# A change to a kernel

A Trainium2 kernel in raw Bass. Each change is traced through the code before it is run; then its result is given, and at the end why.

## The kernel

This version passes the check below. Parts that the changes do not touch are left out, as marked.

~~~python
from contextlib import ExitStack
import concourse.bass as bass
import numpy as np
from concourse import mybir
F32 = mybir.dt.float32
BF16 = mybir.dt.bfloat16
I32 = mybir.dt.int32
U32 = mybir.dt.uint32
ALU = mybir.AluOpType
ACT = mybir.ActivationFunctionType
X = mybir.AxisListType.X
RMAX = bass.bass_isa.ReduceOp.max
RADD = bass.bass_isa.ReduceOp.add
P = 128
T = 32
D = 192
C = 96
H = 12
DH = 16
G = 4
NG = T // G
N = G * P
TE, HE = 3, 64
LAT, HID = 128, 512
E, FF = 8, 768
# ... lines 26 to 29 left out
def per(g, n, k):
    return g * n + k
class Chain:
    def __init__(self, eng, sem):
        self.eng, self.sem, self.k = eng, sem, 0
    def step(self, ins):
        self.k += 1
        ins.then_inc(self.sem, 1)
        self.eng.wait_ge(self.sem, self.k)
    def clear(self):
        self.eng.sem_clear(self.sem)
        self.k = 0
# ... lines 42 to 44 left out
        return np.eye(P, dtype=np.float32)
# ... lines 46 to 73 left out
def tower(nc, a, out):
    with ExitStack() as ctx:
        def sb(name, shape, dt=F32):
            return ctx.enter_context(nc.sbuf_tensor(name, shape, dt))
        def sem(name):
            return ctx.enter_context(nc.semaphore(name))
        bank = [ctx.enter_context(nc.psum_tensor(f"bank{i}", [P, 512], F32)) for i in range(8)]
        resid = sb("resid", [P, T * D])
        R1 = sb("R1", [P, 12288])
        R2 = sb("R2", [P, 9216])
# ... lines 84 to 87 left out
        ident = sb("ident", [P, P])
# ... lines 89 to 92 left out
        mhalf = sb("mhalf", [P, 96])
# ... lines 94 to 98 left out
        WK = sb("WK", [P, 9984])
        used = [0]
        def work(n, dt=F32, fresh=False):
# ... lines 102 to 104 left out
            at = used[0]
# ... lines 106 to 117 left out
        sc = sb("sc", [P, 64])
# ... lines 119 to 139 left out
        def load(eng, dst, src, s=None):
# ... lines 141 to 148 left out
        def tiles(x):
            return x.rearrange("p (t d) -> p t d", d=D)
# ... lines 151 to 178 left out
        flat = fx[:, :, :].rearrange("p t d -> p (t d)")
# ... lines 180 to 184 left out
        amx = sb("amx", [P, 4])
# ... lines 186 to 203 left out
        def group(x, g, w):
# ... lines 205 to 559 left out
        def scalar_attn(act):
# ... lines 561 to 602 left out
            with act.Fori(0, NG) as g:
                act.wait_ge(e_oTp, per(g, 1, 1))
                nc.scalar.activation(xqT[0:C], bank[0][0:C, :].bitcast(BF16).rearrange("p (c n) -> p c n", c=2),
                                     ACT.Copy).then_inc(e_oT, 1)
# ... lines 607 to 610 left out
        class Region:
            def __init__(self, x, at=0):
                self.x, self.at = x, at
            def take(self, n):
                self.at += n
                assert self.at <= self.x.shape[1], self.at
                return self.x[:, self.at - n:self.at]
        def chunks2(x):
            return x.rearrange("p (c n) -> p c n", c=2)
        W = Region(R2)
# ... lines 621 to 624 left out
        fb_qk, fb_vg, fb_p, f_conv, f_convb, f_mask = W.take(4), W.take(VG), W.take(D), W.take(3), W.take(1), W.take(P)
        lw_comp, lw_cat, lw_proj = chunks2(W.take(2 * LAT)), W.take(3 * D + 4 * H + D), chunks2(W.take(2 * D))
# ... lines 627 to 632 stand in the diff
        mw_qk, mw_v, mw_o = chunks2(mw_qk_flat), chunks2(W.take(2 * D)), chunks2(W.take(2 * D))
        m_rb, m_rank = W.take(E), W.take(G * E)
        mb_v, mb_o, mb_qk = W.take(D), W.take(D), W.take(6)
# ... lines 636 to 644 stand in the diff
            for dst, src in pairs:
                sp.dma_start(dst, src, allow_slow_non_contiguous=True).then_inc(sm, 16)
# ... lines 647 to 690 left out
        for dst, name in ((x_ln2g, "L1_ffn_ln2_g"), (x_ln2b, "L1_ffn_ln2_b")):
            loads_m += [(dst[:, 0:1], column(name, 0, P)), (dst[0:HE, 1:2], column(name, P, HE)),
                        (dst[HE:P, 1:2], column(name, P, HE))]
        for o in range(6):
            for j in range(4):
                at = D * (o // 3) + DH * (4 * (o % 3) + j)
# ... lines 697 to 699 left out
        def sync_late(sp):
# ... lines 701 to 707 stand in the diff
        M = 2
        NM = M * P
        def alternate(*programs):
            live = list(programs)
            while live:
                for program in list(live):
                    if next(program, "end") == "end":
                        live.remove(program)
        def in_turns(eng, first, second, over=lambda: None):
# ... lines 717 to 720 left out
        def in_turns_apart(eng, first, second, over=lambda: None):
            p0, p1 = streams
            alternate(first(0, p0))
            over()
            with eng.Fori(0, NG - 1) as g:
                alternate(first(g, p1), second(g, p0))
                alternate(first(g + 1, p0), second(g, p1))
                over()
# ... lines 729 to 738 stand in the diff
            r = regions[0] if regions[0].at + n <= 9984 else regions[1]
            x = r.take(n)
            return x if t is None else x.rearrange("p (t d) -> p t d", t=t)
        for n, a in enumerate(streams):
            a.n, a.bank = n, bank[4 * n:4 * n + 4]
            a.sems = [sem(f"pair{n}_{i}") for i in range(36)]
# ... lines 745 to 759 left out
        def take_turned(a, b, dst, ready, scale=None, bias=None):
# ... lines 761 to 803 left out
        def roots(pool, a, f, at, n=M):
            pool.wait_ge(f.var, at)
            nc.gpsimd.tensor_tensor(a.rs[:, 0:n], a.ve[:, 0:n], mhalf[:, 0:n], ALU.pow).then_inc(f.root, 1)
        def chain_over(ch):
            ch.step(nc.vector.memset(amx[:, :], 0.0))
            ch.clear()
        def loop_ends(v):
            for a in streams:
                for s in a.sems:
                    v.sem_clear(s)
            nc.vector.memset(amx[:, :], 0.0).then_inc(s_loop, 1)
# ... lines 815 to 985 left out
        def scalar_f_2(act, g, a, f):
# ... lines 987 to 1000 left out
            for i in range(M):
# ... lines 1002 to 1004 left out
                nc.scalar.activation(a.y[half, 2, :], a.bank[2 * i + 1][half, P:2 * P], ACT.Copy).then_inc(f.y, 1)
        def vector_rest(v, ch):
# ... lines 1007 to 1009 left out
            nc.vector.memset(mhalf[:, :], -0.5).then_inc(s_pad, 1)
            v.wait_ge(s_pad, 1)
            nc.vector.memset(amx[:, :], 0.0).then_inc(s_loop, 1)
            v.wait_ge(s_loop, 1)
# ... lines 1014 to 1018 left out
        def pool_rest(pool):
            pool.wait_ge(s_loop, 1)
            in_turns_apart(pool, lambda g, a: pool_f_1(pool, g, a, f_signals(a)),
                           lambda g, a: pool_f_2(pool, g, a, f_signals(a)))
            pool.wait_ge(s_loop, 2)
            nc.gpsimd.memset(still[:, 0:1], 0.0)
            in_turns_apart(pool, lambda g, a: pool_l_1(pool, g, a, l_signals(a)),
# ... lines 1026 to 1033 stand in the diff
            pe.wait_ge(s_wf, 16 * len(loads_f + loads_l))
            in_turns_apart(pe, lambda g, a: tensor_f_1(pe, g, a, f_signals(a)),
                           lambda g, a: tensor_f_2(pe, g, a, f_signals(a)))
            pe.wait_ge(s_loop, 2)
            nc.tensor.transpose(bank[0][:, 0:P], ident[:, :], ident[:, :])
            in_turns_apart(pe, lambda g, a: tensor_l_1(pe, g, a, l_signals(a)),
                           lambda g, a: tensor_l_2(pe, g, a, l_signals(a)))
# ... lines 1041 to 1048 stand in the diff
            act.wait_ge(s_wf, 16 * len(loads_f + loads_l))
            in_turns_apart(act, lambda g, a: scalar_f_1(act, g, a, f_signals(a)),
                           lambda g, a: scalar_f_2(act, g, a, f_signals(a)))
            act.wait_ge(s_loop, 2)
            scalar_l_setup(act)
            in_turns_apart(act, lambda g, a: scalar_l_1(act, g, a, l_signals(a)),
# ... lines 1055 to 1063 stand in the diff
            a.lat = take(NM)
# ... lines 1065 to 1327 left out
        def scalar_l_1(act, g, a, f):
# ... lines 1329 to 1363 left out
            for i in range(M):
                act.wait_ge(f.oT_p, per(g, M, i + 1))
                nc.scalar.activation(a.ts[:, i, 0:3, :], a.bank[i][:, 0:384].rearrange("p (k n) -> p k n", k=3),
                                     ACT.Copy).then_inc(f.oT, 1)
# ... lines 1368 to 1381 left out
        regions = [Region(WK, begin[0]), Region(R1, begin[1])]
        for a in streams:
            a.m_qk = take(6 * NM, 6)
            a.m_va = take(M * H * 32).rearrange("p (t h n) -> p t h n", t=M, h=H)
# ... lines 1386 to 1401 stand in the diff
            for a in streams:
# ... lines 1403 to 1415 stand in the diff
            for j in range(4):
# ... lines 1417 to 1423 stand in the diff
            for i in range(M):
# ... lines 1425 to 1440 left out
            for i in range(M):
                ins = nc.vector.tensor_tensor(a.m_va[:, i, :, 0:DH], heads(a.bank[0][:, i * D:(i + 1) * D]), heads(mb_v),
# ... lines 1443 to 1451 stand in the diff
                v.wait_ge(f.top_p, per(g, M, i + 1))
                q = a.m_qk[:, 0:3, i * P:(i + 1) * P]
                nc.vector.tensor_tensor(q, a.bank[i][:, 0:384].rearrange("p (k n) -> p k n", k=3), q,
                                        ALU.add).then_inc(f.topped, 1)
            for i in range(M):
                v.wait_ge(f.pv_p, per(g, M, i + 1))
                ps = a.bank[2 + i][:, 0:384].rearrange("p (h n) -> p h n", n=32)
                ch.step(nc.vector.reciprocal(a.m_den[:, i, :], ps[:, :, DH]))
                nc.vector.tensor_tensor(heads(a.m_ao[:, i, :]), ps[:, :, 0:DH],
                                        a.m_den[:, i, :].unsqueeze(2).to_broadcast([P, H, DH]), ALU.mult).then_inc(f.out, 1)
            yield
            v.wait_ge(f.proj_p, per(g, 1, 1))
            ch.step(nc.vector.tensor_tensor(a.x, a.x, two(a, 2), ALU.add))
            variances(v, ch, a, f, a.x)
            nc.vector.tensor_tensor(tiles_of(g, a), tiles_of(g, a), a.x, ALU.add)
# ... lines 1467 to 1481 stand in the diff
                    sl = slice(32 * j, 32 * j + 32)
                    q, kk = a.m_qk[sl, k, i * P:(i + 1) * P], a.m_qk[sl, 3 + k, i * P:(i + 1) * P]
# ... lines 1484 to 1490 stand in the diff
            pe.wait_ge(f.xT, per(g, 1, 1))
            token_product(a, mw_v, 0, f.v_p)
            yield
            for o in range(6):
                mm = product(a, mw_qk, slice(o * P, (o + 1) * P), a.bank[1 + o // 2][:, (o % 2) * NM:(o % 2 + 1) * NM])
                if o % 2:
# ... lines 1497 to 1505 stand in the diff
            scores(pe, g, a, f, 1, f.scores, False)
            pe.wait_ge(f.rowmax, per(g, M, M))
            for i in range(M):
# ... lines 1509 to 1515 stand in the diff
            pe.wait_ge(f.exp, per(g, M, 1))
# ... lines 1517 to 1540 left out
            for i in range(M):
                for c in range(2):
# ... lines 1543 to 1549 stand in the diff
            for o in range(6):
                if o % 2 == 0:
                    act.wait_ge(f.qk_p, per(g, 3, o // 2 + 1))
                kw = {"scale": DH ** -0.5} if o < 3 else {}
                ins = nc.scalar.activation(a.m_qk[:, o, :], a.bank[1 + o // 2][:, (o % 2) * NM:(o % 2 + 1) * NM], ACT.Identity,
                                           bias=mb_qk[:, o:o + 1], **kw)
                if o % 2:
                    ins.then_inc(f.qk, 1)
        def exponentials(act, g, a, f, i):
            act.wait_ge(f.scoresT, per(g, M, i + 1))
# ... lines 1560 to 1566 stand in the diff
                act.wait_ge(f.oT_p, per(g, M, i + 1))
                nc.scalar.activation(a.m_e[:, i, 0, :], a.bank[i][:, 0:384], ACT.Copy).then_inc(f.oT, 1)
            act.wait_ge(f.T2_p, per(g, 1, 1))
# ... lines 1570 to 1579 stand in the diff
        NX = (2 * T * P + E * (NR - 1)) // NR
        B3 = 3
# ... lines 1582 to 1717 stand in the diff
                e = sp.value_load(x_exi[0:1, bass.ds(i, 1)], min_val=0, max_val=E - 1)
                one = bass.ds(e, 1)
                w1 = AP["L1_ffn_w1"][one]
                for dst, src in ((xw_1a[h], w1[:, 0:P, :].rearrange("a p n -> p (a n)")),
                                 (xw_1b[h][0:HE], w1[:, P:D, 0:PAIRS * P].rearrange("a p n -> p (a n)")),
                                 (xw_1b[h][HE:P], w1[:, P:D, PAIRS * P:FC * P].rearrange("a p n -> p (a n)")),
                                 (xw_2[h], AP["L1_ffn_w2"][one].rearrange("a (f p) n -> p (a f) n", f=FC)),
# ... lines 1725 to 1769 stand in the diff
                    pe.wait_ge(x_xT, per(g, B3, h + 1))
                    pe.wait_ge(x_w[h], per(g, 96, 96))
                    if h > 0 or not first:
                        pe.wait_ge(x_gelu, per(g, B3 * PAIRS, h * PAIRS))
                elif p == 2:
                    pe.wait_ge(x_gelu, per(g, B3 * PAIRS, h * PAIRS + 1))
# ... lines 1776 to 1784 left out
                mm.then_inc(x_up, 1)
            def down(g, h, p):
                pe.wait_ge(x_gelu, per(g, B3 * PAIRS, h * PAIRS + p + 1))
                if p == 0:
                    pe.wait_ge(x_out, per(g, B3, h + 1))
# ... lines 1790 to 1794 left out
                if p == PAIRS - 1:
                    mm.then_inc(x_dn, 1)
            def group_of(g, h, more, first=False):
# ... lines 1798 to 1802 left out
# ... lines 1803 to 1809 stand in the diff
            with pe.Fori(1, TURNS - 1) as g:
                for h in range(B3):
                    group_of(g, h, True)
# ... lines 1813 to 1820 stand in the diff
                    ins = nc.scalar.activation(x_T[h][:, c, :], bank[6][:, c * NR:(c + 1) * NR], ACT.Identity,
                                               scale=x_ln2g[:, c:c + 1], bias=x_ln2b[:, c:c + 1])
                ins.then_inc(x_xT, 1)
            def group_of(g, h, more):
                for p in range(PAIRS):
                    act.wait_ge(x_up, per(g, B3 * PAIRS, h * PAIRS + p + 1))
# ... lines 1827 to 1830 left out
                    ins.then_inc(x_gelu, 1)
# ... lines 1832 to 1841 left out
        def _(sp):
# ... lines 1843 to 1852 left out
            for c in range(2):
                for qk in range(2):
                    dst = wq32[0:C, c, 384 * qk:384 * qk + 384].rearrange("p (h s) -> p h s", s=32)[:, :, 0:DH]
                    src = AP["L0_attn_w_qkv"][C * c:C * c + C, D * qk:D * qk + D].rearrange("p (h s) -> p h s", s=DH)
                    load(sp, dst, src)
            for o in range(6):
                for j in range(4):
                    at = D * (o // 3) + DH * (4 * (o % 3) + j)
# ... lines 1861 to 1865 left out
        def _(v):
# ... lines 1867 to 1907 left out
        def _(pool):
            pool.wait_ge(s_idx, 1)
            for t in range(T):
                pool.indirect_dma_start(out=resid[:, t * D:(t + 1) * D], out_offset=None,
                                        in_=AP["L0_tok_emb_table"],
                                        in_offset=bass.IndirectOffsetOnAxis(ap=ids[:, t:t + 1].bitcast(U32), axis=0)
# ... lines 1914 to 1921 left out
        def _(pe):
            tensor_attn(pe)
        @block.scalar
        def _(act):
# ... lines 1926 to 1957 left out
~~~

## The check

Each version is built for the chip and then run in the instruction-level simulator with its race detector on. The run must end, and the outputs must be finite and agree with the reference within bounds. A version can fail by a data race, a semaphore race, a deadlock, NaN or inf, wrong values, a read of memory that it has not written, or a refusal by the build. The simulator fills memory that was never written with NaN and refuses most reads of bytes that still belong to an earlier tile.

## Change 1, to the kernel above

~~~diff
--- before.py
+++ after.py
@@ -627,6 +627,7 @@
         lw_1, lw_2 = chunks2(W.take(2 * HID)), chunks2(W.take(2 * HID))
         lw_3 = W.take(4 * D).rearrange("p (f n) -> p f n", f=4)
         l_lnw, l_fnw, l_memn, l_hd, l_temp = W.take(2), W.take(2), W.take(2), W.take(H), W.take(1)
+        l_at = W.at
         l_qkn, l_rot, l_cnt, l_tri = W.take(2 * DH), W.take(2 * DH), W.take(P + 1), W.take(P)
         W = Region(R3)
         mw_qk_flat = W.take(2 * 6 * P)
@@ -636,9 +637,10 @@
         m_ln1g, m_ln1b, m_ln2g, m_ln2b, mw_r = W.take(2), W.take(2), W.take(2), W.take(2), chunks2(W.take(2 * E))
         x_ln2g, x_ln2b = W.take(2), W.take(2)
         R3_used = W.at
-        x5_all = R2[:, 0:T * D]
-        zeros = sb("zeros", [P, D])
-        comb_all = sb("comb_all", [P, T * E])
+        WID = D + 2
+        zeros = sb("zeros", [P, WID])
+        Q = Region(sb("routing", [P, T + 2 * E + 2 + P]))
+        r_tok, r_base, r_run, r_dump, r_ones = Q.take(T), Q.take(E), Q.take(E), Q.take(2), Q.take(P)
         decay = sb("decay", [P, 4, 384])
         s_wf, s_wm, s_pad = [sem(n) for n in ("s_wf", "s_wm", "s_pad")]
         def load_rows(sp, sm, pairs):
@@ -701,7 +703,7 @@
             sp.wait_ge(s_att, 1)
             load_rows(sp, s_wf, loads_f + loads_l)
             sp.wait_ge(s_pad, 1)
-            sp.dma_start(xs.rearrange("(r p) d -> p r d", p=P), zeros[:, :].unsqueeze(1).to_broadcast([P, NX * NR // P, D])
+            sp.dma_start(xs.rearrange("(p r) d -> p r d", p=P), zeros[:, :].unsqueeze(1).to_broadcast([P, XR // P, WID])
                          ).then_inc(s_zero, 16)
             load_rows(sp, s_wm, loads_m)
             sync_x(sp)
@@ -729,10 +731,26 @@
             alternate(first(NG - 1, p1), second(NG - 1, p0))
             alternate(second(NG - 1, p1))
             over()
+        def in_turns_routed(eng, first, second, routed, over=lambda: None):
+            p0, p1 = streams
+            alternate(first(0, p0, False))
+            over()
+            alternate(first(0, p1, False), second(0, p0, False))
+            alternate(first(1, p0, True), second(0, p1, False))
+            over()
+            with eng.Fori(1, NG - 1) as g:
+                alternate(first(g, p1, True), second(g, p0, True))
+                alternate(first(g + 1, p0, True), second(g, p1, True))
+                over()
+            alternate(first(NG - 1, p1, True), second(NG - 1, p0, True))
+            alternate(routed(NG, p0), second(NG - 1, p1, True))
+            over()
+            alternate(routed(NG, p1))
+            over()
         class Own:
             pass
         streams = [Own(), Own()]
-        still = sb("still", [P, 4])
+        still = sb("still", [P, 5])
         s_loop = sem("s_loop")
         regions = [Region(WK), Region(R1)]
         def take(n, t=None):
@@ -1026,8 +1044,9 @@
                            lambda g, a: pool_l_2(pool, g, a, l_signals(a)))
             pool.wait_ge(s_loop, 4)
             nc.gpsimd.memset(still[:, 1:2], 0.0)
-            in_turns_apart(pool, lambda g, a: pool_m_1(pool, g, a, m_signals(a)),
-                           lambda g, a: pool_m_2(pool, g, a, m_signals(a)))
+            in_turns_routed(pool, lambda g, a, prev: pool_m_1(pool, g, a, m_signals(a), prev),
+                            lambda g, a, prev: pool_m_2(pool, g, a, m_signals(a), prev),
+                            lambda g, a: pool_routed(pool, g, a, m_signals(a)))
             pool_x(pool)
         def tensor_rest(pe):
             pe.wait_ge(s_loop, 1)
@@ -1041,8 +1060,9 @@
             pe.wait_ge(s_wm, 16 * len(loads_m))
             pe.wait_ge(s_loop, 4)
             nc.tensor.transpose(bank[0][:, 0:P], ident[:, :], ident[:, :])
-            in_turns_apart(pe, lambda g, a: tensor_m_1(pe, g, a, m_signals(a)),
-                           lambda g, a: tensor_m_2(pe, g, a, m_signals(a)))
+            in_turns_routed(pe, lambda g, a, prev: tensor_m_1(pe, g, a, m_signals(a), prev),
+                            lambda g, a, prev: tensor_m_2(pe, g, a, m_signals(a), prev),
+                            lambda g, a: tensor_routed(pe, g, a, m_signals(a)))
             tensor_x(pe)
         def scalar_rest(act):
             act.wait_ge(s_loop, 1)
@@ -1055,9 +1075,10 @@
                            lambda g, a: scalar_l_2(act, g, a, l_signals(a)))
             act.wait_ge(s_wm, 16 * len(loads_m))
             act.wait_ge(s_loop, 4)
-            nc.scalar.activation(still[:, 2:3], mhalf[:, 0:1], ACT.Copy)
-            in_turns_apart(act, lambda g, a: scalar_m_1(act, g, a, m_signals(a)),
-                           lambda g, a: scalar_m_2(act, g, a, m_signals(a)))
+            nc.scalar.activation(still[:, 4:5], mhalf[:, 0:1], ACT.Copy)
+            in_turns_routed(act, lambda g, a, prev: scalar_m_1(act, g, a, m_signals(a), prev),
+                            lambda g, a, prev: scalar_m_2(act, g, a, m_signals(a), prev),
+                            lambda g, a: scalar_routed(act, g, a, m_signals(a)))
             scalar_x(act)
         loop_memory()
         for a in streams:
@@ -1386,16 +1407,20 @@
             a.m_ao, a.m_top = take(M * D, M), take(M * 384, M)
             a.m_e = take(M * 4 * 384).rearrange("p (t j n) -> p t j n", t=M, j=4)
             a.m_den = take(M * H, M)
-        regions = [Region(WK)]
-        all_e = lambda n: take(n * T * E).rearrange("p (n t e) -> p n t e", n=n, e=E)
-        m_lg, m_eg, m_is, m_one = [all_e(1)[:, 0] for _ in range(4)]
-        m_top = take(T)
-        m_rl, m_re = sem("m_rl"), sem("m_re")
+        W = Region(R2)
+        for a in streams:
+            a.r_row = W.take(M * 2 * WID).rearrange("p (t n d) -> p t n d", t=M, n=2)
+            a.r_lg, a.r_eg, a.r_left, a.r_is, a.r_sel, a.r_run, a.r_dest = [W.take(M * E).rearrange("p (t e) -> p t e", t=M)
+                                                                         for _ in range(7)]
+            a.r_one = [W.take(M * E).rearrange("p (t e) -> p t e", t=M) for _ in range(2)]
+            a.r_max, a.r_top, a.r_at = W.take(M), [W.take(M) for _ in range(2)], W.take(2 * M).rearrange("p (n t) -> p n t", n=2)
+            a.r_ati = W.take(2 * M).bitcast(I32).rearrange("p (n t) -> p n t", n=2)
+        assert W.at <= l_at
         def m_signals(a):
             s = Own()
             s.var, s.root, s.x, s.xT_p, s.xT, s.qk_p, s.qk, s.v_p, s.v, s.scores, s.rowmax, s.top_p, s.topped, \
                 s.scoresT, s.exp, s.oT_p, s.oT, s.pv_p, s.out, s.T2_p, s.T2, s.proj_p, s.ffn_in, s.T3_p, s.T3, \
-                s.router_p = a.sems[0:26]
+                s.router_p, s.r_lg, s.r_eg, s.r_sel, s.r_pos_p, s.r_pos, s.r_dst = a.sems[0:32]
             return s
         def vector_m(v, ch):
             v.wait_ge(s_wm, 16 * len(loads_m))
@@ -1403,13 +1428,21 @@
                 ch.step(nc.vector.memset(a.m_va, 0.0))
                 nc.vector.memset(a.m_va[:, :, :, DH], 1.0)
                 nc.vector.memset(a.m_top, 0.0)
+            rank1 = l_cnt[:, P:P + 1]
+            nc.vector.memset(r_run, 0.0)
+            nc.vector.memset(r_ones, 1.0)
+            nc.vector.tensor_scalar(r_base, l_cnt[:, 0:E], float(T * P), -float(T * P) - 1.0, ALU.mult, ALU.add)
+            nc.vector.tensor_scalar(r_tok, l_cnt[:, 0:T], float(P), -float(P) - 1.0, ALU.mult, ALU.add)
+            ch.step(nc.vector.tensor_scalar(r_dump, l_cnt[:, 0:2], float(P), float(T * P - P - 1), ALU.mult, ALU.add))
+            nc.vector.tensor_scalar(r_tok, r_tok, rank1, None, ALU.add)
+            nc.vector.tensor_scalar(r_dump, r_dump, rank1, None, ALU.add)
             ch.step(nc.vector.tensor_scalar(mb_qk[:, 0:3], mb_qk[:, 0:3], DH ** -0.5, None, ALU.mult))
             nc.vector.memset(amx[:, :], 0.0).then_inc(s_loop, 1)
             v.wait_ge(s_loop, 4)
             ch.clear()
-            in_turns_apart(v, lambda g, a: vector_m_1(v, ch, g, a, m_signals(a)),
-                           lambda g, a: vector_m_2(v, ch, g, a, m_signals(a)), lambda: chain_over(ch))
-            loop_ends(v)
+            in_turns_routed(v, lambda g, a, prev: vector_m_1(v, ch, g, a, m_signals(a), prev),
+                            lambda g, a, prev: vector_m_2(v, ch, g, a, m_signals(a), prev),
+                            lambda g, a: vector_routed(v, ch, g, a, m_signals(a)), lambda: chain_over(ch))
         def row_tops(v, g, a, f, i):
             v.wait_ge(f.scores, per(g, M, i + 1))
             top = a.m_top[:, i, :].rearrange("p (k j s) -> p k j s", k=3, j=4)
@@ -1417,7 +1450,7 @@
                 ins = nc.vector.tensor_reduce(top[:, :, j, DH], a.bank[j][:, 0:384].rearrange("p (k n) -> p k n", k=3), X,
                                               ALU.max, negate=True)
             ins.then_inc(f.rowmax, 1)
-        def vector_m_1(v, ch, g, a, f):
+        def vector_m_1(v, ch, g, a, f, prev):
             for i in range(M):
                 ins = nc.vector.bn_stats(a.st[:, i, :], tiles_of(g, a)[:, i, :])
             ch.step(ins)
@@ -1443,9 +1476,13 @@
                                               ALU.add)
             ins.then_inc(f.v, 1)
             ch.step(nc.vector.tensor_tensor(a.x, a.x, wide(mb_o), ALU.add))
-            yield
+            if prev:
+                picked(v, ch, g, a, f)
+            yield
+            if prev:
+                placed(v, ch, g, a, f)
             row_tops(v, g, a, f, 0)
-        def vector_m_2(v, ch, g, a, f):
+        def vector_m_2(v, ch, g, a, f, prev):
             row_tops(v, g, a, f, 1)
             yield
             for i in range(M):
@@ -1467,15 +1504,74 @@
             normalised(v, a, f, a.x, a.xr, per(g, 2, 2)).then_inc(f.ffn_in, 1)
             yield
             v.wait_ge(f.router_p, per(g, 1, 1))
-            ch.step(nc.vector.tensor_tensor(
-                comb_all[:, bass.ds((g * 2 + a.n) * (M * E), M * E)].rearrange("p (t e) -> p t e", t=M),
-                a.bank[0][:, 0:M * E].rearrange("p (t e) -> p t e", t=M), m_rb.unsqueeze(1).to_broadcast([P, M, E]), ALU.add))
-        def pool_m_1(pool, g, a, f):
+            ch.step(nc.vector.tensor_tensor(a.r_lg, a.bank[0][:, 0:M * E].rearrange("p (t e) -> p t e", t=M),
+                                            m_rb.unsqueeze(1).to_broadcast([P, M, E]), ALU.add))
+            ch.step(nc.vector.tensor_reduce(a.r_max, a.r_lg, X, ALU.max))
+            nc.vector.tensor_tensor(a.r_lg, a.r_lg, over_e8(a.r_max), ALU.subtract).then_inc(f.r_lg, 1)
+        def over_e8(x):
+            return x.unsqueeze(2).to_broadcast([P, M, E])
+        def picked(v, ch, g, a, f):
+            v.wait_ge(f.r_eg, per(g, 1, 0))
+            left = a.r_eg
+            for n in range(2):
+                one = a.r_one[n]
+                ch.step(nc.vector.tensor_reduce(a.r_top[n], left, X, ALU.max))
+                ch.step(nc.vector.tensor_tensor(a.r_is, left, over_e8(a.r_top[n]), ALU.is_ge))
+                ch.step(nc.vector.tensor_tensor(a.r_is, a.r_is, m_rank[:, 0:E].unsqueeze(1).to_broadcast([P, M, E]), ALU.mult))
+                ch.step(nc.vector.tensor_reduce(a.r_max, a.r_is, X, ALU.max))
+                ch.step(nc.vector.tensor_tensor(one, a.r_is, over_e8(a.r_max), ALU.is_equal))
+                if n == 0:
+                    ch.step(nc.vector.scalar_tensor_tensor(out=a.r_left, in0=one, scalar=-2.0, in1=a.r_eg, op0=ALU.mult,
+                                                           op1=ALU.add))
+                    left = a.r_left
+            nc.vector.tensor_copy(a.r_run[:, 0, :], r_run)
+            ch.step(nc.vector.tensor_tensor(a.r_sel, a.r_one[0], a.r_one[1], ALU.add))
+            ch.step(nc.vector.tensor_tensor(a.r_run[:, 1, :], r_run, a.r_sel[:, 0, :], ALU.add))
+            nc.vector.tensor_tensor(r_run, a.r_run[:, 1, :], a.r_sel[:, 1, :], ALU.add).then_inc(f.r_sel, 1)
+        def placed(v, ch, g, a, f):
+            nc.vector.tensor_tensor(a.r_max, a.r_top[0], a.r_top[1], ALU.add).then_inc(f.r_sel, 1)
+            v.wait_ge(f.r_sel, per(g, 2, 0))
+            ch.step(nc.vector.reciprocal(a.r_max, a.r_max))
+            for n in range(2):
+                nc.vector.tensor_tensor(a.r_row[:, :, n, 1], a.r_top[n], a.r_max, ALU.mult)
+            nc.vector.tensor_copy(a.r_row[:, :, :, 0],
+                                  r_tok[:, bass.ds((g * 2 + (a.n - 2)) * M, M)].unsqueeze(2).to_broadcast([P, M, 2]))
+            v.wait_ge(f.r_pos_p, per(g, 1, 0))
+            nc.vector.tensor_tensor(a.r_dest, a.bank[0][:, 384:384 + M * E].rearrange("p (t e) -> p t e", t=M),
+                                    r_base.unsqueeze(1).to_broadcast([P, M, E]), ALU.add).then_inc(f.r_pos, 1)
+            v.wait_ge(f.r_pos, per(g, 1, 0))
+            for n in range(2):
+                ch.step(nc.vector.tensor_tensor(a.r_is, a.r_dest, a.r_one[n], ALU.mult))
+                ch.step(nc.vector.tensor_reduce(a.r_at[:, n], a.r_is, X, ALU.add))
+            nc.vector.tensor_copy(a.r_ati, a.r_at).then_inc(f.r_dst, 1)
+        def vector_routed(v, ch, g, a, f):
+            picked(v, ch, g, a, f)
+            placed(v, ch, g, a, f)
+            yield
+        def pool_m_1(pool, g, a, f, prev):
             roots(pool, a, f, per(g, 2, 1), 2 * M)
             yield
-        def pool_m_2(pool, g, a, f):
+            if prev:
+                send(pool, g, a, f)
+        def pool_m_2(pool, g, a, f, prev):
+            if prev:
+                pool.wait_ge(x_sc[a.n], per(g, 80, 0))
             roots(pool, a, f, per(g, 2, 2))
             yield
+        def pool_routed(pool, g, a, f):
+            send(pool, g, a, f)
+            yield
+        def send(pool, g, a, f):
+            pool.wait_ge(f.r_dst, per(g, 1, 0))
+            nc.gpsimd.tensor_tensor(still[:, 2 + a.n:3 + a.n], mhalf[:, 0:1], mhalf[:, 0:1], ALU.add)
+            for i in range(M):
+                for n in range(2):
+                    pool.indirect_dma_start(out=xs, out_offset=bass.IndirectOffsetOnAxis(
+                        ap=a.r_ati[:, n, i:i + 1].bitcast(U32), axis=0), in_=a.r_row[:, i, n, :], in_offset=None
+                    ).then_inc(x_sc[a.n], 16)
+            pair = g * 2 + (a.n - 2)
+            pool.dma_start(acc[bass.ds(pair * (M * P), M * P), :].rearrange("(t p) d -> p t d", p=P),
+                           tiles(resid[:, bass.ds(pair * (M * D), M * D)])).then_inc(x_sc[a.n], 16)
         def scores(pe, g, a, f, i, done, turned):
             for k in range(3):
                 for j in range(4):
@@ -1484,7 +1580,7 @@
                     x, y = (kk, q) if turned else (q, kk)
                     mm = nc.tensor.matmul(a.bank[j][:, k * P:(k + 1) * P], x, y, start=True, stop=True)
             mm.then_inc(done, 1)
-        def tensor_m_1(pe, g, a, f):
+        def tensor_m_1(pe, g, a, f, prev):
             pe.wait_ge(f.x, per(g, 1, 1))
             turn(a, a.xr, 0, f.xT_p)
             yield
@@ -1497,9 +1593,13 @@
                     mm.then_inc(f.qk_p, 1)
                 if o == 1:
                     yield
+            if prev:
+                positions(pe, g, a, f)
             yield
             pe.wait_ge(f.qk, per(g, 3, 3))
             pe.wait_ge(f.v, per(g, 1, 1))
+            if prev:
+                pe.wait_ge(f.r_pos, per(g, 1, 0))
             scores(pe, g, a, f, 0, f.scores, False)
             yield
             pe.wait_ge(f.rowmax, per(g, M, 1))
@@ -1509,7 +1609,7 @@
                 for k in range(3):
                     mm = nc.tensor.transpose(a.bank[i][:, k * P:(k + 1) * P], a.m_top[:, i, k * P:(k + 1) * P], ident[:, :])
                 mm.then_inc(f.top_p, 1)
-        def tensor_m_2(pe, g, a, f):
+        def tensor_m_2(pe, g, a, f, prev):
             pe.wait_ge(f.topped, per(g, M, M))
             scores(pe, g, a, f, 0, f.scoresT, True)
             yield
@@ -1543,7 +1643,15 @@
                     mm = nc.tensor.matmul(a.bank[0][:, i * E:(i + 1) * E], a.xT[0:C, c, i * P:(i + 1) * P], mw_r[0:C, c, :],
                                           start=(c == 0), stop=(c == 1))
             mm.then_inc(f.router_p, 1)
-        def scalar_m_1(act, g, a, f):
+        def positions(pe, g, a, f):
+            pe.wait_ge(f.r_sel, per(g, 2, -1))
+            at = a.bank[0][:, 384:384 + M * E]
+            nc.tensor.matmul(at, l_tri, a.r_sel.rearrange("p t e -> p (t e)"), start=True, stop=False)
+            nc.tensor.matmul(at, r_ones, a.r_run.rearrange("p t e -> p (t e)"), start=False, stop=True).then_inc(f.r_pos_p, 1)
+        def tensor_routed(pe, g, a, f):
+            positions(pe, g, a, f)
+            yield
+        def scalar_m_1(act, g, a, f, prev):
             act.wait_ge(f.xT_p, per(g, 1, 1))
             take_turned(a, 0, a.xT, f.xT, scale=m_ln1g, bias=m_ln1b)
             yield
@@ -1560,7 +1668,7 @@
             for j in range(4):
                 ins = nc.scalar.activation(a.m_e[:, i, j, :], a.bank[j][:, 0:384], ACT.Exp)
             ins.then_inc(f.exp, 1)
-        def scalar_m_2(act, g, a, f):
+        def scalar_m_2(act, g, a, f, prev):
             exponentials(act, g, a, f, 0)
             exponentials(act, g, a, f, 1)
             for i in range(M):
@@ -1570,10 +1678,14 @@
             take_turned(a, 1, a.xT, f.T2)
             yield
             act.wait_ge(f.ffn_in, per(g, 1, 1))
-            nc.scalar.activation(x5_all[:, bass.ds((g * 2 + a.n) * (M * D), M * D)].rearrange("p (t d) -> p t d", t=M), a.xr,
-                                 ACT.Copy)
+            for i in range(M):
+                nc.scalar.activation(a.r_row[:, i, :, 2:WID], a.xr[:, i, :].unsqueeze(1).to_broadcast([P, 2, D]), ACT.Copy)
             act.wait_ge(f.T3_p, per(g, 1, 1))
             take_turned(a, 3, a.xT, f.T3, scale=m_ln2g, bias=m_ln2b)
+            act.wait_ge(f.r_lg, per(g, 1, 1))
+            nc.scalar.activation(a.r_eg, a.r_lg, ACT.Exp).then_inc(f.r_eg, 1)
+        def scalar_routed(act, g, a, f):
+            yield
         NR = 2 * P
         NT = NR // P
         NP = T * P // NR
@@ -1582,136 +1694,104 @@
         assert NX % B3 == 0
         TURNS = NX // B3
         PAIRS = FC // 2
-        xs = nc.dram_tensor("moe_rows_in", (NX * NR, D), F32).ap()
-        ys = nc.dram_tensor("moe_rows_out", (NX * NR, D), F32).ap()
+        XR = E * T * P + NR
+        xs = nc.dram_tensor("moe_rows_in", (XR, WID), F32).ap()
+        acc = nc.dram_tensor("moe_sum", (T * P + NR, D), F32).ap()
         W = Region(R1)
         xw_1a, xw_1b = [W.take(FC * P) for _ in range(B3)], [W.take(PAIRS * P) for _ in range(B3)]
         xw_2 = [W.take(FC * D).rearrange("p (f n) -> p f n", f=FC) for _ in range(B3)]
-        x_T, x_in = [chunks2(W.take(2 * NR)) for _ in range(B3)], [W.take(NT * 2 * P).rearrange("p (t d) -> p t d", t=NT) for _ in range(B3)]
+        x_T, x_in = [chunks2(W.take(2 * NR)) for _ in range(B3)], [W.take(NT * (WID + HE)).rearrange("p (t d) -> p t d", t=NT)
+                                                            for _ in range(B3)]
         W = Region(R3[:, R3_used:])
         x_hid = [W.take(NR) for _ in range(FC)]
-        x_sel, x_c0, x_c1, x_dest = [all_e(1)[:, 0] for _ in range(4)]
-        x_ng, x_first, x_end = take(E), take(E), take(E)
-        x_more, x_steps = take(E * NP, E), take(NP)
-        x_which = take(NX * E, NX)
-        x_p = [take(T) for _ in range(2)]
-        x_at = [take(T) for _ in range(2)]
-        x_ati = [take(T).bitcast(I32) for _ in range(2)]
-        x_ex, x_exi = take(NX), take(NX).bitcast(I32)
-        x_ones = take(P)
+        regions = [Region(WK)]
+        x_ng, x_end = take(E), take(E)
+        x_more, x_steps = take(E * NP).rearrange("p (e n) -> p e n", e=E), take(NP)
+        x_which, x_whose = [take(NX * E).rearrange("p (k e) -> p k e", e=E) for _ in range(2)]
+        x_ex, x_from, x_row = take(NX), take(NX), take(NX)
+        x_exi, x_rowi = take(NX).bitcast(I32), take(NX).bitcast(I32)
         xb_1, xb_2 = [take(FC) for _ in range(B3)], [take(D) for _ in range(B3)]
-        x_y = [take(NT * D, NT) for _ in range(B3)]
-        KT = 8
-        x_got = R1[:, :].rearrange("p (k n t d) -> p k n t d", k=T // KT, n=2, d=D)
-        x_sel_r, x_pos_p, x_read, x_dst, x_sc, x_turned, x_xT, x_up, x_gelu, x_dn, x_out, x_done = [
-            sem("x_" + n) for n in ("sel", "pos_p", "read", "dst", "sc", "turned", "xT", "up", "gelu", "dn", "out", "done")]
-        x_w, x_x, x_st = [[sem(f"x_{n}{b}") for b in range(B3)] for n in ("w", "x", "st")]
-        x_dup = streams[0].sems[T // KT]
-        x_end_st, s_zero = sem("x_end_st"), sem("s_zero")
-        x_g = streams[0].sems[0:T // KT]
+        x_y = [take(NT * D).rearrange("p (t d) -> p t d", t=NT) for _ in range(B3)]
+        x_z = [take(NT) for _ in range(B3)]
+        x_id = [take(NT).bitcast(I32) for _ in range(B3)]
+        x_sel_r, x_pos_p, x_read, x_dup, x_turned, x_xT, x_up, x_gelu, x_dn, x_out, x_add, x_end_st, s_zero = [
+            sem("x_" + n) for n in ("sel", "pos_p", "read", "dup", "turned", "xT", "up", "gelu", "dn", "out", "add", "end_st",
+                                    "zero")]
+        x_w, x_x = [[sem(f"x_{n}{b}") for b in range(B3)] for n in ("w", "x")]
+        x_sc = [sem(f"x_sc{b}") for b in range(2)]
         def vector_x(v, ch):
-            b8 = lambda x: x.unsqueeze(2).to_broadcast([P, T, E])
-            over_t = lambda x: x.unsqueeze(1).to_broadcast([P, T, E])
-            lg = comb_all[:, :].rearrange("p (t e) -> p t e", t=T)
-            one = [m_is, m_one]
-            v.wait_ge(s_loop, 5)
-            ch.step(nc.vector.tensor_reduce(m_top, lg, X, ALU.max))
-            nc.vector.tensor_tensor(m_lg, lg, b8(m_top), ALU.subtract).then_inc(m_rl, 1)
-            v.wait_ge(m_re, 1)
-            ch.step(nc.vector.tensor_copy(m_lg, m_eg))
-            for n in range(2):
-                ch.step(nc.vector.tensor_reduce(m_top, m_lg, X, ALU.max))
-                ch.step(nc.vector.tensor_tensor(one[n], m_lg, b8(m_top), ALU.is_ge))
-                ch.step(nc.vector.tensor_tensor(one[n], one[n], over_t(m_rank[:, 0:E]), ALU.mult))
-                ch.step(nc.vector.tensor_reduce(m_top, one[n], X, ALU.max))
-                ch.step(nc.vector.tensor_tensor(one[n], one[n], b8(m_top), ALU.is_equal))
-                if n == 0:
-                    ch.step(nc.vector.scalar_tensor_tensor(out=m_lg, in0=one[0], scalar=-2.0, in1=m_lg, op0=ALU.mult,
-                                                           op1=ALU.add))
-            ch.step(nc.vector.memset(x_ones, 1.0))
-            nc.vector.tensor_tensor(x_sel, one[0], one[1], ALU.add).then_inc(x_sel_r, 1)
-            for n in range(2):
-                ch.step(nc.vector.tensor_tensor(m_lg, one[n], m_eg, ALU.mult))
-                ch.step(nc.vector.tensor_reduce(x_p[n], m_lg, X, ALU.add))
-            ch.step(nc.vector.tensor_tensor(m_top, x_p[0], x_p[1], ALU.add))
-            ch.step(nc.vector.reciprocal(m_top, m_top))
-            for n in range(2):
-                ch.step(nc.vector.tensor_tensor(x_p[n], x_p[n], m_top, ALU.mult))
+            nc.vector.memset(amx[:, :], 0.0).then_inc(x_sel_r, 1)
             v.wait_ge(x_pos_p, 1)
-            tot = bank[1][:, 0:T * E].rearrange("p (t e) -> p t e", t=T)
-            ch.step(nc.vector.tensor_copy(x_c0, tot))
-            a, b = x_c0, x_c1
-            s = 1
-            while s < T:
-                nc.vector.tensor_copy(b[:, 0:s, :], a[:, 0:s, :])
-                ch.step(nc.vector.tensor_tensor(b[:, s:T, :], a[:, s:T, :], a[:, 0:T - s, :], ALU.add))
-                a, b, s = b, a, 2 * s
+            tot = bank[0][:, 400:400 + E]
             ch.step(nc.vector.tensor_scalar(x_steps, l_cnt[:, 0:NP], -1.0, float(NR), ALU.add, ALU.mult))
-            ch.step(nc.vector.tensor_tensor(x_more, a[:, T - 1, :].unsqueeze(2).to_broadcast([P, E, NP]),
+            ch.step(nc.vector.tensor_tensor(x_more, tot.unsqueeze(2).to_broadcast([P, E, NP]),
                                             x_steps.unsqueeze(1).to_broadcast([P, E, NP]), ALU.is_gt))
             ch.step(nc.vector.tensor_reduce(x_ng, x_more, X, ALU.add))
             ch.step(nc.vector.tensor_copy(x_end, x_ng))
             for e in range(1, E):
                 ch.step(nc.vector.tensor_tensor(x_end[:, e:e + 1], x_end[:, e:e + 1], x_end[:, e - 1:e], ALU.add))
-            ch.step(nc.vector.tensor_tensor(x_first, x_end, x_ng, ALU.subtract))
-            ch.step(nc.vector.tensor_tensor(x_which, l_cnt[:, 0:NX].unsqueeze(2).to_broadcast([P, NX, E]),
+            group = l_cnt[:, 0:NX]
+            ch.step(nc.vector.tensor_tensor(x_which, group.unsqueeze(2).to_broadcast([P, NX, E]),
                                             x_end.unsqueeze(1).to_broadcast([P, NX, E]), ALU.is_gt))
             ch.step(nc.vector.tensor_reduce(x_ex, x_which, X, ALU.add))
-            ch.step(nc.vector.tensor_scalar(x_ex, x_ex, float(E - 1), None, ALU.min))
-            nc.vector.tensor_copy(x_exi, x_ex).then_inc(x_read, 1)
-            ch.step(nc.vector.tensor_tensor(x_dest, a, tot, ALU.subtract))
-            ch.step(nc.vector.tensor_tensor(x_dest, x_dest, bank[0][:, 0:T * E].rearrange("p (t e) -> p t e", t=T), ALU.add))
-            ch.step(nc.vector.tensor_scalar(x_first, x_first, float(NR), -1.0, ALU.mult, ALU.add))
-            ch.step(nc.vector.tensor_tensor(x_dest, x_dest, over_t(x_first), ALU.add))
-            for n in range(2):
-                ch.step(nc.vector.tensor_tensor(b, x_dest, one[n], ALU.mult))
-                ch.step(nc.vector.tensor_reduce(x_at[n], b, X, ALU.add))
-                nc.vector.tensor_copy(x_ati[n], x_at[n]).then_inc(x_dst, 1)
-            v.wait_ge(x_dst, 2)
+            nc.vector.tensor_scalar(x_from, x_ex, float(E - 1), None, ALU.min)
+            ch.step(nc.vector.tensor_tensor(x_whose, x_which, x_ng.unsqueeze(1).to_broadcast([P, NX, E]), ALU.mult))
+            nc.vector.tensor_copy(x_exi, x_from)
+            ch.step(nc.vector.tensor_reduce(x_row, x_whose, X, ALU.add))
+            ch.step(nc.vector.tensor_tensor(x_row, group, x_row, ALU.subtract))
+            ch.step(nc.vector.tensor_scalar(x_row, x_row, -1.0, float(NR), ALU.add, ALU.mult))
+            ch.step(nc.vector.scalar_tensor_tensor(out=x_row, in0=x_ex, scalar=float(T * P), in1=x_row, op0=ALU.mult, op1=ALU.add))
+            ch.step(nc.vector.tensor_scalar(x_row, x_row, float(E * T * P), None, ALU.min))
+            nc.vector.tensor_copy(x_rowi, x_row).then_inc(x_read, 1)
             ch.step(nc.vector.memset(amx[:, :], 0.0))
             nc.vector.memset(amx[:, :], 0.0).then_inc(x_out, 1)
             ch.clear()
-            def outputs(g, h):
+            def outputs(g, h, first=False):
+                if not first:
+                    v.wait_ge(x_add, per(g, 32 * B3, 32 * (h - 2)))
+                w = lambda t: x_in[h][:, t, 1:2]
+                v.wait_ge(x_w[h], per(g, 96, 96))
+                for t in range(NT):
+                    nc.vector.tensor_scalar(x_y[h][:, t, :], xb_2[h], w(t), None, ALU.mult)
+                ch.step(nc.vector.scalar_tensor_tensor(out=x_z[h], in0=x_in[h][:, :, 1], scalar=0.0, in1=r_dump, op0=ALU.is_equal,
+                                                       op1=ALU.mult))
+                ch.step(nc.vector.tensor_tensor(x_z[h], x_z[h], x_in[h][:, :, 0], ALU.max))
+                nc.vector.tensor_copy(x_id[h], x_z[h])
                 v.wait_ge(x_dn, per(g, B3, h + 1))
                 for t in range(NT):
-                    ins = nc.vector.tensor_tensor(x_y[h][:, t, :], bank[4 + t][:, 0:D], xb_2[h], ALU.add)
+                    ins = nc.vector.scalar_tensor_tensor(out=x_y[h][:, t, :], in0=bank[4 + t][:, 0:D], scalar=w(t),
+                                                         in1=x_y[h][:, t, :], op0=ALU.mult, op1=ALU.add)
                 ins.then_inc(x_out, 1)
             def doubled(g, h):
                 v.wait_ge(x_x[h], per(g, 16, 16))
-                nc.vector.tensor_copy(x_in[h][:, :, D:2 * P], x_in[h][:, :, P:D]).then_inc(x_dup, 1)
+                nc.vector.tensor_copy(x_in[h][:, :, WID:WID + HE], x_in[h][:, :, WID - HE:WID]).then_inc(x_dup, 1)
             doubled(0, 0)
-            with v.Fori(0, TURNS - 1) as g:
+            for h in range(B3):
+                doubled(*((0, h + 1) if h < B3 - 1 else (1, 0)))
+                outputs(0, h, True)
+            ch.step(nc.vector.memset(amx[:, :], 0.0))
+            ch.clear()
+            with v.Fori(1, TURNS - 1) as g:
                 for h in range(B3):
                     doubled(*((g, h + 1) if h < B3 - 1 else (g + 1, 0)))
                     outputs(g, h)
+                ch.step(nc.vector.memset(amx[:, :], 0.0))
+                ch.clear()
             for h in range(B3):
                 if h < B3 - 1:
                     doubled(TURNS - 1, h + 1)
                 outputs(TURNS - 1, h)
-            for k in range(T // KT):
-                v.wait_ge(x_g[k], 16 * 2 * KT)
-                for n in range(2):
-                    w = x_p[n][:, k * KT:(k + 1) * KT].unsqueeze(2).to_broadcast([P, KT, D])
-                    ins = nc.vector.tensor_tensor(x_got[:, k, n], x_got[:, k, n], w, ALU.mult)
-                ch.step(ins)
-                ch.step(nc.vector.tensor_tensor(x_got[:, k, 0], x_got[:, k, 0], x_got[:, k, 1], ALU.add))
-                nc.vector.tensor_tensor(x_got[:, k, 0], x_got[:, k, 0], tiles(resid[:, k * KT * D:(k + 1) * KT * D]),
-                                        ALU.add).then_inc(x_done, 1)
         def pool_x(pool):
-            pool.wait_ge(s_zero, 16)
-            pool.wait_ge(x_dst, 2)
-            for t in range(T):
-                for n in range(2):
-                    pool.indirect_dma_start(out=xs, out_offset=bass.IndirectOffsetOnAxis(ap=x_ati[n][:, t:t + 1].bitcast(U32),
-                                                                                         axis=0),
-                                            in_=x5_all[:, t * D:(t + 1) * D], in_offset=None).then_inc(x_sc, 16)
-            for h in range(B3):
-                pool.wait_ge(x_st[h], 16 * TURNS)
-            for t in range(T):
-                for n in range(2):
-                    pool.indirect_dma_start(out=x_got[:, t // KT, n, t % KT, :], out_offset=None, in_=ys,
-                                            in_offset=bass.IndirectOffsetOnAxis(ap=x_ati[n][:, t:t + 1].bitcast(U32), axis=0)
-                                            ).then_inc(x_g[t // KT], 16)
+            with pool.Fori(0, TURNS) as g:
+                for h in range(B3):
+                    pool.wait_ge(x_out, per(g, B3, h + 2))
+                    nc.gpsimd.tensor_tensor(still[:, 0:1], mhalf[:, 0:1], mhalf[:, 0:1], ALU.add)
+                    for t in range(NT):
+                        pool.indirect_dma_start(out=acc, out_offset=bass.IndirectOffsetOnAxis(
+                            ap=x_id[h][:, t:t + 1].bitcast(U32), axis=0), in_=x_y[h][:, t, :], in_offset=None,
+                            compute_op=ALU.add).then_inc(x_add, 16)
+                    pool.wait_ge(x_add, per(g, 32 * B3, 32 * (h + 1)))
+                    nc.gpsimd.tensor_tensor(still[:, 1:2], mhalf[:, 0:1], mhalf[:, 0:1], ALU.add)
         def sync_x(sp):
             def load_weights(g, h):
                 i = g * B3 + h
@@ -1725,45 +1805,35 @@
                                  (xb_1[h], AP["L1_ffn_b1"][:, bass.ds(e * FC, FC)]),
                                  (xb_2[h], AP["L1_ffn_b2"][one].rearrange("a d -> (a d)").partition_broadcast(P))):
                     sp.dma_start(dst, src, allow_slow_non_contiguous=True).then_inc(x_w[h], 16)
-            def rows_of(x, g, h):
-                return x[bass.ds(g * (B3 * NR) + h * NR, NR), :].rearrange("(t p) d -> p t d", p=P)
             def load_rows_of(g, h):
-                sp.dma_start(x_in[h][:, :, 0:D], rows_of(xs, g, h)).then_inc(x_x[h], 16)
-            def store(g, h, more=False):
-                sp.wait_ge(x_out, per(g, B3, h + 2))
-                sp.dma_start(rows_of(ys, g, h), x_y[h]).then_inc(x_st[h], 16)
-                if more:
-                    load_weights(g + 1, h)
-                sp.wait_ge(x_st[h], per(g, 16, 16))
-                if more:
-                    load_rows_of(g + 1, h)
+                r = sp.value_load(x_rowi[0:1, bass.ds(g * B3 + h, 1)], min_val=0, max_val=E * T * P)
+                sp.dma_start(x_in[h][:, :, 0:WID], xs[bass.ds(r, NR), :].rearrange("(t p) d -> p t d", p=P)
+                             ).then_inc(x_x[h], 16)
             sp.wait_ge(x_read, 1)
             for h in range(B3):
                 load_weights(0, h)
-            sp.wait_ge(x_sc, 16 * 2 * T)
-            for h in range(B3):
+                if h == 0:
+                    sp.wait_ge(x_sc[0], 80 * NG)
+                    sp.wait_ge(x_sc[1], 80 * NG)
                 load_rows_of(0, h)
             with sp.Fori(0, TURNS - 1) as g:
                 for h in range(B3):
-                    store(g, h, True)
-            for h in range(B3):
-                store(TURNS - 1, h)
-            o_v = out.rearrange("t p d -> p t d")
-            for k in range(T // KT):
-                sp.wait_ge(x_done, k + 1)
-                sp.dma_start(o_v[:, k * KT:(k + 1) * KT, :], x_got[:, k, 0]).then_inc(x_end_st, 16)
-            sp.wait_ge(x_end_st, 16 * (T // KT))
+                    sp.wait_ge(x_out, per(g, B3, h + 2))
+                    load_weights(g + 1, h)
+                    load_rows_of(g + 1, h)
+            sp.wait_ge(x_add, 32 * NX)
+            flat = lambda x: x.rearrange("r d -> (r d)").rearrange("(p n) -> p n", p=P)
+            sp.dma_start(flat(out.rearrange("t p d -> (t p) d")), flat(acc[0:T * P, :])).then_inc(x_end_st, 16)
+            sp.wait_ge(x_end_st, 16)
         def tensor_x(pe):
             pe.wait_ge(x_sel_r, 1)
-            sel = x_sel.rearrange("p t e -> p (t e)")
-            nc.tensor.matmul(bank[0][:, 0:T * E], l_tri, sel, start=True, stop=True)
-            nc.tensor.matmul(bank[1][:, 0:T * E], x_ones, sel, start=True, stop=True).then_inc(x_pos_p, 1)
+            nc.tensor.matmul(bank[0][:, 400:400 + E], r_ones, r_run, start=True, stop=True).then_inc(x_pos_p, 1)
             def turn_rows(g, h):
                 pe.wait_ge(x_dup, per(g, B3, h + 1))
                 for t in range(NT):
-                    nc.tensor.transpose(bank[6][:, t * P:(t + 1) * P], x_in[h][:, t, 0:P], ident[:, :])
+                    nc.tensor.transpose(bank[6][:, t * P:(t + 1) * P], x_in[h][:, t, 2:2 + P], ident[:, :])
                     mm = nc.tensor.transpose(bank[6][:, NR + t * P:NR + (t + 1) * P],
-                                             x_in[h][:, t, P:2 * P], ident[:, :])
+                                             x_in[h][:, t, 2 + P:2 + 2 * P], ident[:, :])
                 mm.then_inc(x_turned, 1)
             def up(g, h, p, first=False):
                 if p == 0:
@@ -1803,7 +1873,6 @@
                 up(g, h, 2)
                 down(g, h, 1)
                 down(g, h, 2)
-            pe.wait_ge(x_dst, 2)
             turn_rows(0, 0)
             for h in range(B3):
                 group_of(0, h, True, True)
@@ -1813,8 +1882,6 @@
             for h in range(B3):
                 group_of(TURNS - 1, h, h < B3 - 1)
         def scalar_x(act):
-            act.wait_ge(m_rl, 1)
-            nc.scalar.activation(m_eg, m_lg, ACT.Exp).then_inc(m_re, 1)
             def take_rows(g, h):
                 act.wait_ge(x_turned, per(g, B3, h + 1))
                 for c in range(2):
~~~

### Trace

1. The diff, hunk by hunk.
- `l_at` marks a point in R2. `x5_all` and `comb_all` go; `zeros` widens to 194; `r_tok, r_base, r_run, r_dump, r_ones` are new.
- The zeroing DMA of `xs` has a new shape, still `.then_inc(s_zero, 16)`.
- `in_turns_routed` is added, and `still` grows to 5 columns.
- pool, PE and ACT use the routed order.
- `r_*` stream buffers are placed at the start of R2, with six more stream semaphores.
- `vector_m` gets setup ops; `loop_ends(v)` goes.
- `picked`, `placed`, `send` and `positions` are new: bank[0] columns 384:400, DRAM `xs` and `acc`, `x_sc[0..1]`.
- ACT writes `r_row` and `r_eg`.
- The expert phase has new shapes, `x_add`, `x_id` and an accumulating scatter into `acc`. The old `pool_x` waits, the PE wait on `x_dst` and the `ys` stores go.

2. Routed order, NG = 8. Before the loop come first(0,p0), then first(0,p1) with second(0,p0), then first(1,p0,True) with second(0,p1). The loop runs g = 1..6 and ends with first(7,p0). After it come first(7,p1) with second(7,p0), routed(8,p0) with second(7,p1), and routed(8,p1). Each stream sends 8 times. The index `g * 2 + (a.n - 2)` gives pair 0 at g=1,n=0 and pair 15 at g=8,n=1, so it is in range.

3. Routing semaphores. `picked` waits `r_eg` >= g, which is 1 at g=1, set in second(0). `picked` and `placed` each add one to `r_sel`, both from the Vector engine: PE waits for 2g-1 and `placed` for 2g, so 1 and 2 at g=1, 15 and 16 at g=8. `r_pos_p`, `r_pos` and `r_dst` rise once per send. No cycle shows.

4. Does `positions` hit bank[0] while Vector reads the V product there? The V adds precede `picked` in Vector's program, with a `ch.step` after them, and PE waits for `r_sel`. Vector then reads 384:400 and raises `r_pos`, and PE waits for it before `scores`. The `start=True` clears written-bits only, and the V sums are already read. At the end, `tot` in 400:408 is consumed by a step before `x_dup`, on which `turn_rows(0,0)` waits; this stands in for the removed `x_dst` wait.

5. Reuse of `r_row`. `send` makes 4 scatters and one resid copy, 5 x 16 = 80 on `x_sc[a.n]`. In second(g) the pool waits for 80g before `roots`, and that root leads to `ffn_in`, on which ACT waits before writing `r_row`. At g=1 that is 80, the one send issued so far; at g=7 it is 560. ACT's row writes precede its `r_eg`, which Vector awaits before `r_dst`. Closed.

6. Numbers, taking `l_cnt` as 1, 2, ... with p+1 in column P (its fill is left out). `r_tok` = 128t + p, `r_dump` = 4096 + p and 4224 + p, `r_base` = 4096e - 1, to which an inclusive count is added. NX = (8192 + 2040)//256 = 39 and TURNS = 13. `XR` = 33024, and a start row clamped at 32768 reads 256 rows exactly to the end.

7. Space. R2: each stream takes 776 + 112 + 32 + 2 + 4 + 4 + 4 = 934, together 1868; `lw_1, lw_2` alone are 2048 below `l_at`. R1: 3 x (768 + 384 + 1152 + 512 + 516) = 9996 of 12288. Both fit.

8. Who orders the zeros in `xs` before the scatters? The writer is `sp.dma_start(xs.rearrange("(p r) d -> p r d", p=P), zeros...)` with `.then_inc(s_zero, 16)`. Before the change `pool_x` opened with `pool.wait_ge(s_zero, 16)` before any scatter, and SP read `xs` only after `x_sc`, so SP was covered through the pool. That block is removed. No added line waits on `s_zero`; the name appears only in its declaration and this increment.

9. Could another wait cover it? The zeroing is followed on SP by `load_rows(sp, s_wm, loads_m)`, and Vector waits `s_wm` for all of those before raising `s_loop` to 4, on which the pool waits. That proves the loads landed; the zeroing was issued earlier from the same engine. The Trainium skill's DMA page says completion is not FIFO per issuing engine, and that two DMAs through the same engine or queue are not ordered without waiting on the first one's semaphore. A later load using fewer rings says nothing of the other rings of the zeroing. The pool's chain in `send` is `r_dst`, from Vector, with no `s_zero` behind it in the printed lines. Lines 1014 to 1018 and others are left out and cannot be judged.

10. The consequence: the first scatter, at g=1 of p0, writes rows of `xs` that the zeroing DMA also writes, with no edge. SP's `load_rows_of(0, 0)` waits `x_sc[0]` and `x_sc[1]` at 640 each, so it reads padding rows of `xs` with no edge from the zeroing either. Both are write-write or write-read pairs on DRAM with nothing between them. Time may put the zeroing first, but time is not an order.

11. Expert loop. `x_out` starts at 1; the pool waits 3g + h + 2. Vector waits `x_add` at 96g + 32(h-2) before rewriting `x_y[h]`: at g=1,h=0 that is 32, the first pair of scatters; at g=12,h=2 it is 1152. The pool waits out each pair before the next, so accumulates on one token are ordered. The final 32 x 39 = 1248 covers the copy to `out`. The copies into `acc` reach the adds through SP's `x_sc` waits, `x_x` and `x_out`.

12. A second doubt: rows 4096 to 4351 of `acc` are never written, yet padded rows accumulate into them. The add reads NaN there. Those rows never reach `out`, which takes `acc[0:T * P]`, so the output stays finite; whether the read itself is refused depends on how the simulator treats a DRAM accumulate. This comes later than step 10.

13. Weighing: the lost `s_zero` wait leaves the scatters and SP's reads of `xs` unordered with the zeroing on every schedule, and it is met first. The never-written dump rows come second, as NaN or an unwritten read. The forecast is a data race on `xs`.

Verdict before the run: it fails with a data race (chance of passing: 22 in 100).

### Result

The version deadlocked.

~~~text
DeadlockException: Deadlock detected!
simulate(): machine quiescent with 65 timeline(s) still parked — deadlock:
  core 0 I-184: parked on SemWait { wait: SyncWait { sync_type: semaphore, id: 233, ant_name: Some("x_read"), wait_mode: sem_ge_imm, wait_value: Some(1), wait_reg: None }, receive_overhead_ns: 0 }
  core 0 I-3604: parked on SemWait { wait: SyncWait { sync_type: semaphore, id: 186, ant_name: Some("pair0_29"), wait_mode: sem_ge_imm, wait_value: Some(8), wait_reg: None }, receive_overhead_ns: 7 }
  core 0 I-4309: parked on SemWait { wait: SyncWait { sync_type: semaphore, id: 188, ant_name: Some("pair0_31"), wait_mode: sem_ge_imm, wait_value: Some(8), wait_reg: None }, receive_overhead_ns: 35 }
[cut]
~~~

## Trying a fix

The printed lines, cut after three, show waits for `x_read` 1 (SP), `pair0_29` 8 and `pair0_31` 8. By `m_signals` the latter are stream 0's `r_pos_p`, awaited by `placed(8, p0)`, and `r_dst`, awaited by `send(8, p0)`. `vector_routed` runs `picked` and `placed` before its only `yield`, so Vector needs `positions(8, p0)` before it starts `vector_m_2(7, p1)`. On PE that call follows the end of `tensor_m_1(7, p1)`, which waits `rowmax` for `per(7, 2, 2)` = 16. Count 16 comes from `row_tops(..., 1)`, the first act of `vector_m_2(7, p1)`: a cycle. The loop escapes it by the `yield` between `picked` and `placed` in `vector_m_1`. A repair can let that row top run before `placed`; moving the `yield` copies the loop's order. The other routed programs need no such move.

~~~diff
--- before.py
+++ after.py
@@ -1547,6 +1547,6 @@
         def vector_routed(v, ch, g, a, f):
             picked(v, ch, g, a, f)
+            yield
             placed(v, ch, g, a, f)
-            yield
         def pool_m_1(pool, g, a, f, prev):
             roots(pool, a, f, per(g, 2, 1), 2 * M)
~~~

Vector now runs `picked(8, p0)`, then the second row top of p1, then `placed(8, p0)`. PE can finish `tensor_m_1(7, p1)` and issue `positions`; the pool then sends and goes on to the roots. For p1 at g = 8 `alternate` still runs both halves. No count or space changes. The deadlock may have hidden the missing `s_zero` wait of steps 8 to 10 and the unwritten `acc` rows of step 12, which together weigh about as much as a pass. Chance of passing: 54 in 100.

The patched version failed with a data race.

~~~text
RaceCondition: Single-core race (core 0)
WRITE(still) without proper synchronization with prior op WRITE(still) which is Pool instruction #305, but this WRITE is only synchronized with Pool instructions through #298.
Prior Instruction I-4351 :  PL TensorTensor wait:S[x_out]>=R[Pool_tmp_4348] out=[dt.float32@still_set:[[5, 128], [1, 1]]] in=[dt.float32@mhalf_set:[[96, 128], [1, 1]], dt.float32@mhalf_set:[[96, 128], [1, 1]]] op=AluOpType.add 
Current Instruction I-4367 :  PL TensorTensor wait:S[x_out]>=R[Pool_tmp_4364] out=[dt.float32@still_set:[[5, 128], [1, 1]]] in=[dt.float32@mhalf_set:[[96, 128], [1, 1]], dt.float32@mhalf_set:[[96, 128], [1, 1]]] op=AluOpType.add 
~~~

### A second try, on top of the first

The first fault is gone; another it hid shows. The prior and current instructions are the two `still[:, 0:1]` writes of `pool_x` at h = 0 and h = 1, each behind an `x_out` wait. The earlier is Pool #305, but the later is synchronised only through #298. `x_out` comes from Vector and `x_add` from DMAs; neither write raises a semaphore, so no wait covers the earlier write. `still[:, 1:2]` repeats the slip. In `send` the columns are spaced by waited roots. This repair counts these writes and makes each wait for the one before, even across turns; 2 * B3 per turn does so. The waits stand at the writes, leaving the scatters' waits alone. Steps 8 to 10 and 12 remain true of the code: `s_zero` goes unawaited and the dump rows of `acc` unwritten; both are mended too.

~~~diff
--- before.py
+++ after.py
@@ -704,4 +704,6 @@
             load_rows(sp, s_wf, loads_f + loads_l)
             sp.wait_ge(s_pad, 1)
+            sp.dma_start(acc[T * P:T * P + NR, :].rearrange("(r p) d -> p r d", p=P),
+                         zeros[:, 0:D].unsqueeze(1).to_broadcast([P, NR // P, D])).then_inc(s_zero, 16)
             sp.dma_start(xs.rearrange("(p r) d -> p r d", p=P), zeros[:, :].unsqueeze(1).to_broadcast([P, XR // P, WID])
                          ).then_inc(s_zero, 16)
@@ -1044,4 +1046,5 @@
                            lambda g, a: pool_l_2(pool, g, a, l_signals(a)))
             pool.wait_ge(s_loop, 4)
+            pool.wait_ge(s_zero, 32)
             nc.gpsimd.memset(still[:, 1:2], 0.0)
             in_turns_routed(pool, lambda g, a, prev: pool_m_1(pool, g, a, m_signals(a), prev),
@@ -1720,4 +1723,5 @@
         x_w, x_x = [[sem(f"x_{n}{b}") for b in range(B3)] for n in ("w", "x")]
         x_sc = [sem(f"x_sc{b}") for b in range(2)]
+        x_still = sem("x_still")
         def vector_x(v, ch):
             nc.vector.memset(amx[:, :], 0.0).then_inc(x_sel_r, 1)
@@ -1785,12 +1789,14 @@
             with pool.Fori(0, TURNS) as g:
                 for h in range(B3):
+                    pool.wait_ge(x_still, per(g, 2 * B3, 2 * h))
                     pool.wait_ge(x_out, per(g, B3, h + 2))
-                    nc.gpsimd.tensor_tensor(still[:, 0:1], mhalf[:, 0:1], mhalf[:, 0:1], ALU.add)
+                    nc.gpsimd.tensor_tensor(still[:, 0:1], mhalf[:, 0:1], mhalf[:, 0:1], ALU.add).then_inc(x_still, 1)
                     for t in range(NT):
                         pool.indirect_dma_start(out=acc, out_offset=bass.IndirectOffsetOnAxis(
                             ap=x_id[h][:, t:t + 1].bitcast(U32), axis=0), in_=x_y[h][:, t, :], in_offset=None,
                             compute_op=ALU.add).then_inc(x_add, 16)
+                    pool.wait_ge(x_still, per(g, 2 * B3, 2 * h + 1))
                     pool.wait_ge(x_add, per(g, 32 * B3, 32 * (h + 1)))
-                    nc.gpsimd.tensor_tensor(still[:, 1:2], mhalf[:, 0:1], mhalf[:, 0:1], ALU.add)
+                    nc.gpsimd.tensor_tensor(still[:, 1:2], mhalf[:, 0:1], mhalf[:, 0:1], ALU.add).then_inc(x_still, 1)
         def sync_x(sp):
             def load_weights(g, h):
~~~

Before each write `x_still` must hold 6g + 2h or 6g + 2h + 1, exactly the writes issued so far, so both columns are ordered and no wait can starve. Two zeroing DMAs raise `s_zero` to 32, which the pool awaits before any scatter; `x_sc` carries that order to SP. The version keeps fewer semaphores than the kernel before the change, so one more should fit. Later expert turns and the final copy are still unproven. Chance of passing: 66 in 100.

The patched version passed the check.

The run confirms that no deadlock or race is reported any more; the version was not run on a chip. Counting the `still` writes cures the reported race, though nothing printed reads those columns. The first try's `yield` keeps the routed order. The added `s_zero` wait also holds the pool's roots until both zeroing DMAs have landed. No run tested the `s_zero` wait or the zeroed `acc` rows alone, so the need for either is not proven. The second try said that step 10 remains true of the code; only the missing direct wait on `s_zero` is printed, not that no order exists. The first try named the `yield` between `picked` and `placed` as what saves the loop; a `yield` in the left-out lines 1425 to 1440 of `vector_m_1` would let the row top run as early, so that sentence is not fully backed.

## Why change 1 failed

The rule that decides the deadlock comes from the code: each engine meets its waits in program order, so a wait before a `yield` must not stand ahead of an increment that the awaited engine still needs. The earlier kernel ended with `alternate(second(NG - 1, p1))` alone, so nothing stood ahead of `vector_m_2(7, p1)` on Vector. A chip would hang too, since the cycle lies in the waits themselves.

The second fault has its own rule: two Pool writes of the same bytes need an explicit drain between them or a wait that covers the first, by its own increment or by that of a later Pool compute instruction. The message counts in this way, with its "through #298", and the waited roots cover the `still` writes of `send`, which raise nothing themselves. The Trainium skill's GPSIMD page says that consecutive Pool instructions are not a barrier between the Q7 cores, though each core keeps its own partitions in order. Here both writes start at the same partition and put down the same value, so a chip would hardly show this race, and the `x_still` waits answer the checker more than a fault in the results. The earlier `pool_x` had no such writes.

The trace in hindsight. Step 3 went wrong: "No cycle shows" rested on the totals of the routing semaphores, which are right. Step 2 had written the tail order, but its segments were never run on PE and Vector together. The printed `rowmax` wait at the end of `tensor_m_1`, the opening line of `vector_m_2` and the missing `yield` in `vector_routed` show the cycle.

Step 11 recounted the sums of the expert loop rightly, but did not look at the two `still` writes in it, which the first try's run reported.

Steps 10 and 13 were overclaimed; steps 8 and 9 kept to the printed lines. With the first try's patch the run went past the first scatters into `xs` and on to `pool_x` without reporting a race there. Why the checker accepted this is not shown; the `s_wm` wait or a wait in the left-out lines may serve. "On every schedule" did not follow. The Trainium skill's DMA page says completion is not FIFO per issuing engine, so the chip question is open for the version without the added `s_zero` wait. The unwritten `acc` rows of step 12 were never reported; the patched version zeroes them, which no run tested alone. The recounted sums of steps 5, 6 and 7 hold.

To carry over. When a software-pipelined loop gets a new tail that pairs stages differently, run the tail segment by segment on every engine: a cross-engine wait placed before a `yield` must not precede the other stage's increment that the awaited engine still needs. Then check each repeated Pool write, a dummy one too, for an explicit drain or a wait that counts the write before it or a later compute instruction of the same engine.
